# A change to a kernel

A Trainium2 kernel in raw Bass. Each change is traced through the code before it is run; then its result is given, and at the end why.

## The inputs

From the reference program:

~~~python
kernel_name = 'mk_gps_d1_gnn_r8_508ab7'
~~~

The reference program's inputs, by name, type and shape:

~~~text
x: float32 [1250, 1024]
src: int32 [20000]
dst: int32 [20000]
L0_gnn_W: float32 [1024, 1024]
L0_gnn_b: float32 [1024]
L0_mix_Wq: float32 [1024, 1024]
L0_mix_bq: float32 [1024]
L0_mix_Wk: float32 [1024, 1024]
L0_mix_bk: float32 [1024]
L0_mix_Wv: float32 [1024, 1024]
L0_mix_bv: float32 [1024]
L0_mix_Wo: float32 [1024, 1024]
L0_mix_bo: float32 [1024]
L0_mix_orf: float32 [256, 64]
L0_ffn_gate_w: float32 [8, 1024]
L0_ffn_gate_b: float32 [8]
L0_ffn_expert_w: float32 [8, 1024, 1024]
L0_ffn_expert_b: float32 [8, 1024]
~~~

## The kernel

This version passes the check below. Parts that the changes do not touch are left out, as marked.

~~~python
from contextlib import ExitStack
import concourse.bass as bass
from concourse import mybir
P = 128
N, D = 1250, 1024
TT = -(-N // P)
NP = TT * P
LAST = N - (TT - 1) * P
KT = D // P
CW = 512
NC = D // CW
H, DK, M = 16, 64, 256
# ... lines 13 to 43 left out
ds = bass.ds
def gps_layer(nc, x, dst_pairs, src_cols, dst_cols, wg, bg, wq, bq, wk, bk, wv, bv, wo, bo, orf,
              gate_w, gate_b, expert_w, expert_b, out):
    x2n_half = [nc.dram_tensor(f"x2n_half{c}", [NP, CW], F32, kind="Internal").ap() for c in range(NC)]
    h_half = nc.dram_tensor("h_half", [TT, P, CW], F32, kind="Internal").ap()
    rests = nc.dram_tensor("count_rests", [TT + 1, P, NP], F32R, kind="Internal").ap()
    y1 = nc.dram_tensor("y1_scratch", [NC, TT, P, CW], F32, kind="Internal").ap()
    ctx = ExitStack()
    with ctx:
        def sem(name):
            return ctx.enter_context(nc.semaphore(name))
        def keep(name, shape, dt, where=ctx):
            return where.enter_context(nc.sbuf_tensor(name, shape, dt))
# ... lines 57 to 89 left out
        xg = keep("xg", [P, NC, CW], F32, s0)
# ... lines 91 to 112 left out
        qf = keep("qf", [P, CW], F32, pb)
        sqf = keep("sqf", [P, CW], F32, pb)
# ... lines 115 to 164 left out
        pb.close()
        kvs = keep("kvs", [P, 2, MH, DK + 1], F32, pa)
        rec = keep("rec", [P, TT // 2], F32, pa)
        orfh = keep("orfh", [P, M], F32R, pa)
        orfl = keep("orfl", [P, M], F32R, pa)
        negr = keep("negr", [P, M], F32R, pa)
        pa.close()
        last_raw = ohs[:, 0:2, :].rearrange("p a n -> p (a n)").bitcast(F32)
        bg0 = ohs[:, 2:4, :].rearrange("p a n -> p (a n)").bitcast(F32)[:, 0:2 * QW].rearrange("p (s n) -> p s n", n=QW)
        wqh, wql = (wqh0, wqh1), (wql0, wql1)
        def counts(b):
            return ATf[:, b + 1, :] if b < TT - 1 else last_raw
        def xn_tile(t):
            return xn_low[:, t, :] if t < TT // 2 else xn_high[:, t - TT // 2, :]
# ... lines 179 to 187 stand in the diff
        xhat = keep("xhat", [P, 2, D], F32, pr)
        x2T = keep("x2T", [P, 2, KT, P], F32, pr)
        pr.close()
        mwh0 = keep("mwh0", [P, KT, D], F32R)
        pw = ExitStack()
        mraw = [keep(f"mraw{i}", [P, KT, D], F32, pw) for i in range(2)]
        pw.close()
        mwl0 = keep("mwl0", [P, KT, D], F32R)
        mwl1 = keep("mwl1", [P, KT, D], F32R)
        mwh, mwl = (mwh0, mwh1), (mwl0, mwl1)
        mth = keep("mth", [P, KT, P], F32R)
        mtl = keep("mtl", [P, KT, P], F32R)
        ybuf = keep("ybuf", [P, NC, CW], F32)
        ebb = keep("ebb", [P, D], F32)
        stats = keep("stats", [P, TT, NC, 6], F32)
# ... lines 203 to 236 left out
        here = keep("here", [P, NC], I32)
# ... lines 238 to 242 left out
        def bank(b, n=CW):
# ... lines 244 to 288 left out
        class Rows:
            def __init__(self, name, chunks):
                self.chunks = chunks
                self.raw, self.before = raw_in, 16 * (NQ * KT // 4)
                self.whigh = sem(f"{name}_whigh")
                self.wready = sem(f"{name}_wready")
                self.high = sem(f"{name}_high")
# ... lines 296 to 298 left out
        ro = Rows("ro", NC)
# ... lines 300 to 310 left out
        proj_done = sem("proj_done")
# ... lines 312 to 345 left out
        xg_ready = [sem(f"xg_ready{i}") for i in range(NC)]
# ... lines 347 to 349 left out
        mw_raw = [sem(f"mw_raw{k}") for k in range(KT)]
        mw_high = sem("mw_high")
# ... lines 352 to 354 left out
        y_copied = [sem(f"y_copied{c}") for c in range(NC)]
# ... lines 356 to 360 left out
        s_out = sem("s_out")
        block = ctx.enter_context(nc.Block())
        def apart(eng):
            eng.sem_inc(s_apart, 1)
        def tiles(eng, e):
            more = eng.value_load(cnti[0:1, 0, ds(e, 1)], min_val=1, max_val=TT - 1)
            begin = eng.value_load(cnti[0:1, 3, ds(e, 1)], min_val=0, max_val=MAXT - 1)
# ... lines 368 to 370 left out
        def pairs(eng, pair):
            with eng.Fori(0, KT - 1) as j:
                pair(nc.s_assert_within(j, 0, KT - 2, skip_runtime_bounds_check_because="the loop's bound"), False)
            pair(KT - 1, True)
        def experts(eng, expert):
            with eng.Fori(0, E // 2 - 1) as e2:
                for par in range(2):
                    expert(nc.s_assert_within(2 * e2 + par, 0, E - 3, skip_runtime_bounds_check_because="a pair below the last"), par, False)
            for par in range(2):
                expert(E - 2 + par, par, par == 1)
        def stored(i, n):
            return 16 * (n // RING + (i < n % RING))
        def graph_over(eng):
            eng.wait_ge(g_free, TILES)
            for i in range(RING):
                eng.wait_ge(g_out[i], stored(i, TILES))
        def rest_tiles(eng):
            eng.wait_ge(rest_count, 1)
            return eng.value_load(fixi[0:1, 0:1], min_val=1, max_val=TT * TT)
        def rest_tile(n):
            b = (n * 205) >> 11
# ... lines 392 to 397 stand in the diff
        def _(sp):
            sp.dma_start(dpi[:, :], dst_pairs).then_inc(s_edges[0], 16)
            sp.dma_start(sci[:, :], src_cols).then_inc(s_edges[1], 16)
            sp.dma_start(dci[:, :], dst_cols).then_inc(s_edges[2], 16)
            for t in range(TT):
                sp.dma_start(xn_tile(t), x[t * P:(t + 1) * P, :]).then_inc(s_x[t], 16)
            for i, b in enumerate((bk, bv, bq)):
                sp.dma_start(biasT[:, i, :], b).then_inc(s_bias[0], 16)
            for i in range(NQ * KT):
                q, k = i // KT, i % KT
                if i >= 4:
                    sp.wait_ge(w_ready, i - 3)
                sp.dma_start(raw_g[:, i % 4, :], wg[q // 2, k, :, (q % 2) * QW:(q % 2 + 1) * QW]).then_inc(raw_in[i % 4], 16)
            for i in range(SPILL, TILES):
                q, t = i // TT, i % TT
                if i == DEG_AT:
                    sp.wait_ge(at_done, TT)
# ... lines 415 to 428 stand in the diff
                    sp.wait_ge(g_out[u % RING], stored(u % RING, u))
                sp.dma_start(xrow[:, u % RING, :], x[t * P:(t + 1) * P, q * QW:(q + 1) * QW]).then_inc(g_x[u % RING], 16)
            def store_y(u):
                q, t = u // TT, u % TT
                sp.wait_ge(g_free, u + 1)
                sp.dma_start(y1[q // 2, t, :, (q % 2) * QW:(q % 2 + 1) * QW], xrow[:, u % RING, :]).then_inc(g_out[u % RING], 16)
            sp.wait_ge(tile_done, TILES)
            sp.wait_ge(h_bias, TT)
            sp.wait_ge(s_degcol, TT)
            sp.dma_start(bob[:, :], bo.broadcast_to([P, D])).then_inc(s_bias[4], 16)
            sp.wait_ge(rest_stored, 16 * (TT + 1))
            sp.wait_ge(rest_sum, TT)
            for u in range(4):
                load_x(u)
            for i in range(2):
                sp.wait_ge(h_stored[i], 16 * SPILL // 2)
            sp.dma_start(bg1[:, :, :], bg[:, CW:D].rearrange("a (s n) -> a s n", n=QW).broadcast_to([P, 2, QW])).then_inc(s_bias[3], 16)
# ... lines 446 to 448 left out
                if u + 4 < TILES:
                    load_x(u + 4)
                if u in (TT - 1, 2 * TT - 1):
                    i = u // TT
                    sp.wait_ge(g_done, u + 1)
                    sp.dma_start(hrf[:, i], h_half.rearrange("t p n -> p t n")[:, :, i * QW:(i + 1) * QW]).then_inc(h_loaded, 16)
                if u == TT + 4:
                    sp.wait_ge(a_w, START + 1)
                    sp.dma_start(hraw[:, :, :], wv[0]).then_inc(a_raw, 16)
            sp.wait_ge(g_done, TILES)
            sp.dma_start(qf[:, 0:M], orf).then_inc(a_orf, 16)
            sp.wait_ge(a_w, START + 2)
            sp.dma_start(hraw[:, :, :], wq[0]).then_inc(a_raw, 16)
            with sp.Fori(1, KT) as j:
# ... lines 463 to 475 stand in the diff
                    sp.dma_start(yrow[:, i, :], y1[0, ds(2 * g + i, 1)].rearrange("a p n -> (a p) n")).then_inc(o_y[i], 16)
            def load_slab(e, par, k):
                src = expert_w[e, k] if isinstance(e, int) else expert_w[ds(e, 1), k].rearrange("a p n -> (a p) n")
                sp.dma_start(mraw[par][:, k, :], src).then_inc(mw_raw[k], 16)
            def load_expert(e, par):
                for k in range(KT):
                    load_slab(e, par, k)
            def load_bias(e):
                sp.dma_start(ebb[:, :], expert_b[ds(e, 1)].broadcast_to([P, D])).then_inc(eb_ready, 16)
            def store_x2n(t):
                sp.wait_ge(s_xhat, t + 1)
# ... lines 487 to 505 stand in the diff
            sp.wait_ge(ro.high, NC * TT)
            sp.wait_ge(ro.free, NC * TT + 2)
# ... lines 508 to 517 stand in the diff
                if not (isinstance(e, int) and e >= E - 2):
                    sp.wait_ge(prod_done, T + 1)
                    load_expert(e + 2, par)
                if not last:
                    for c in range(NC):
                        sp.wait_ge(y_copied[c], T + 3)
                    load_bias(e + 1)
            sp.wait_ge(s_cnti, 1)
            experts(sp, expert)
            more, begin = tiles(sp, E - 1)
            sp.wait_ge(y_added, 16 * (begin + more + 1))
            apart(sp)
            sp.wait_ge(s_out, 16 * TT)
        @block.gpsimd
        def _(pool):
            g = nc.gpsimd
            g.memset(ident[:, :], 0.0).then_inc(s_const, 1)
            g.memset(eye[:, :], 0.0).then_inc(s_const, 1)
            g.memset(zero[:, :], 0.0).then_inc(s_const, 1)
# ... lines 537 to 556 left out
            pool.sem_inc(ro.free, 2)
            pool.sem_inc(proj_done, 6)
# ... lines 559 to 564 left out
            for c in range(NC):
# ... lines 566 to 574 left out
            def low_quarter(q):
                for k in range(KT):
                    i = KT * q + k
                    pool.wait_ge(w_high, i + 1)
                    g.tensor_tensor(wql[q % 2][:, k, :], raw_g[:, i % 4, :], wqh[q % 2][:, k, :].bitcast(F32),
                                    ALU.subtract).then_inc(w_ready, 1)
            def degrees(b):
# ... lines 582 to 585 left out
                g.tensor_tensor(counts(b).bitcast(F32R), counts(b), AT[:, b, :].bitcast(F32), ALU.subtract).then_inc(rest_made, 1)
# ... lines 587 to 603 left out
            def split_head(j, i):
                pool.wait_ge(proj_done, 9 * j + 3 * i)
# ... lines 606 to 609 left out
                g.tensor_tensor(hw[:, i, 1], hraw[:, :, :], hw[:, i, 0].bitcast(F32), ALU.subtract).then_inc(a_w, 1)
            rest_pool = rest_tiles(pool)
            def load_rest(b, t):
                g.dma_start(restb[:, :], rests[ds(b, 1), :, ds(t * P, P)].rearrange("a p n -> (a p) n")).then_inc(rest_ready, 16)
# ... lines 614 to 616 left out
            def add_rests(q):
                with pool.Fori(0, rest_pool) as n:
# ... lines 619 to 624 left out
                    g.dma_start(y1[q // 2, ds(t, 1), :, (q % 2) * QW:(q % 2 + 1) * QW].rearrange("a p n -> (a p) n"), resty[:, :],
                                accum_op=ALU.add).then_inc(rest_added, 16)
                    pool.wait_ge(rest_added, 16 * (k + 1))
                    pool.sem_inc(rest_over, 1)
            pool.wait_ge(rest_stored, 16 * (TT + 1))
            pool.wait_ge(s_bias[4], 16)
            load_rest(0, 0)
            for u in range(TILES):
                q = u // TT
                if u % TT == 4 and u > TT:
                    add_rests(q - 1)
                pool.wait_ge(g_x[u % RING], 16 * (u // RING + 1))
                g.tensor_tensor(xrow[:, u % RING, :], xrow[:, u % RING, :], bob[:, q * QW:(q + 1) * QW], ALU.add).then_inc(xb_ready, 1)
                if u in (TT, TT + 8):
                    split_head(0, (u - TT) // 8)
# ... lines 640 to 656 stand in the diff
            g.memset(tk[:, :, N:NP].bitcast(F32), 0.0).then_inc(a_cst, 1)
            g.memset(sk[:, :, N:NP].bitcast(F32), 0.0).then_inc(a_cst, 1)
            g.memset(qphi[:, :, N:NP], 1.0).then_inc(a_cst, 1)
            pool.wait_ge(a_orf, 16)
            g.tensor_copy(orfh[:, :], qf[:, 0:M]).then_inc(a_cst, 1)
            pool.wait_ge(a_cst, 6)
            g.tensor_tensor(orfl[:, :], qf[:, 0:M], orfh[:, :].bitcast(F32), ALU.subtract).then_inc(a_cst, 1)
            split_head(0, 2)
# ... lines 665 to 672 stand in the diff
                   allow_small_or_imprecise_dtypes=True).then_inc(s_route_const, 1)
            g.iota(tokhi[:, :], [[0, 2], [P, TT]], base=-FAR, channel_multiplier=0,
                   allow_small_or_imprecise_dtypes=True).then_inc(s_route_const, 1)
            g.iota(toklo[:, :], [[0, 1]], base=0, channel_multiplier=1,
                   allow_small_or_imprecise_dtypes=True).then_inc(s_route_const, 1)
            g.memset(inside[:, :, 1:TT], 1.0).then_inc(s_route_const, 1)
            g.memset(inside[:, :, 0:1], 0.0).then_inc(s_route_const, 1)
            g.memset(firsts[:, 0:1], 0.0).then_inc(s_route_const, 1)
            g.memset(upper[:, :], 1.0).then_inc(s_route_const, 1)
            g.iota(nums[:, :], [[1, P]], base=0, channel_multiplier=0,
                   allow_small_or_imprecise_dtypes=True).then_inc(s_route_const, 1)
            g.iota(starts[:, :], [[P, MAXT]], base=0, channel_multiplier=0,
                   allow_small_or_imprecise_dtypes=True).then_inc(s_route_const, 1)
            pool.wait_ge(s_route_const, 10)
            g.affine_select(out=upper[:, :], in_=upper[:, :], compare_op=ALU.is_gt, fill=0.0, base=0,
                            pattern=[[1, P]], channel_multiplier=-1).then_inc(s_route_const, 1)
            def low(k):
                pool.wait_ge(mw_high, k + 1)
                g.tensor_tensor(mwl0[:, k, :], mraw[0][:, k, :], mwh0[:, k, :].bitcast(F32),
                                ALU.subtract).then_inc(mw_ready, 1)
            for t in range(TT):
                pool.wait_ge(s_mean, t + 1)
# ... lines 695 to 703 stand in the diff
                apart(pool)
                g.tensor_copy(here[:, c:c + 1], slots[:, ds(T, 1)]).then_inc(here_ready, 1)
                pool.wait_ge(here_ready, 2 * T + c - 1)
                apart(pool)
                g.indirect_dma_start(xg[:, c, :], None, x2n_half[c][:, :],
                                     bass.IndirectOffsetOnAxis(ap=here[:, c:c + 1], axis=0)).then_inc(xg_ready[c], 16)
            pool.wait_ge(slots_ready, 1)
            pool.wait_ge(s_cnti, 1)
            for i in range(2):
                pool.wait_ge(x2n_stored[i], 16 * NC * TT // 2)
            for c in range(NC):
                g.indirect_dma_start(xg[:, c, :], None, x2n_half[c][:, :],
                                     bass.IndirectOffsetOnAxis(ap=slots[:, 0:1], axis=0)).then_inc(xg_ready[c], 16)
            def aim(T):
                apart(pool)
                g.tensor_copy(there[:, :], target[:, ds(T, 1)]).then_inc(there_ready, 1)
            def add_tile(T):
                pool.wait_ge(y_scaled, NC * (T + 1))
# ... lines 722 to 737 left out
            pool.wait_ge(s_out, 16 * TT)
            add_tile(0)
            with pool.Fori(2, begin + more + 1) as T:
# ... lines 741 to 747 left out
        def _(act):
# ... lines 749 to 758 left out
            def high_quarter(q):
                for k in range(KT):
# ... lines 761 to 764 left out
                    a.activation(wqh[q % 2][:, k, :], raw_g[:, i % 4, :], ACT.Copy).then_inc(w_high, 1)
# ... lines 766 to 768 left out
            def keep_block(b):
# ... lines 770 to 777 left out
                a.activation(AT[:, b, :], of, ACT.Copy)
                a.activation(counts(b), of, ACT.Copy).then_inc(at_evac, 1)
# ... lines 780 to 785 left out
            for i in range(2 * TT):
                t, k0 = i // 2, 4 * (i % 2)
                act.wait_ge(xt_done, i + 1)
                a.activation(xh[:, k0:k0 + 4, t * P:(t + 1) * P],
                             bank(3 + i % 4).rearrange("p (k n) -> p k n", k=4), ACT.Copy).then_inc(xt_high, 1)
            high_quarter(1)
            for i in range(TILES):
# ... lines 793 to 799 left out
                if i == TILES - 1:
                    act.wait_ge(s_dis, 1)
                    high_scaled(0)
                act.wait_ge(tile_done, i + 1)
                if i < SPILL:
                    to = hrf[:, q, t, :]
                else:
                    to = spill[:, i % 2, :]
                    if i >= SPILL + 2:
                        act.wait_ge(h_stored[i % 2], 16 * ((i - SPILL) // 2))
                a.activation(to, bank(7 - i % 2, QW), ACT.Copy).then_inc(tile_evac, 1)
            for q in range(1, NQ):
                high_scaled(q)
            def high_tile(r, src, p, at):
# ... lines 814 to 822 stand in the diff
                    for p in range(2):
                        act.wait_ge(r.done, TT * c + 2 * g + p + 1)
                        high_tile(r, src, p, ds(P * (2 * g + 2 + p), P))
                for p in range(2):
                    act.wait_ge(r.done, TT * c + TT - 1 + p)
                    high_tile(r, src, p, slice(p * P, (p + 1) * P))
            act.wait_ge(a_cst, 7)
            act.wait_ge(s_bias[0], 48)
            act.wait_ge(xt_low, 2 * TT)
            def project(j, i, wi):
                c0, n = THIRDS[i % 3]
                act.wait_ge(proj_done, 6 + 9 * j + 3 * wi + i % 3 + 1)
                act.wait_ge(t_done, START + 6 * j + i)
                act.wait_ge(sq_ready, START + 6 * j + i)
                act.wait_ge(s_done, START + 6 * j + i)
                apart(act)
                a.activation(qf[:, 0:n], bank(i % 3, n), ACT.Identity,
                             bias=biasT[:, wi, ds(j, 1)]).then_inc(qf_ready, 1)
# ... lines 841 to 844 left out
                a.activation(sk[0:64, 0, c0:c0 + n], sqf[0:64, 0:n], ACT.Copy)
                a.activation(sk[64:128, 1, c0:c0 + n], sqf[64:128, 0:n], ACT.Copy).then_inc(s_hi, 1)
            def pair(j, last):
                act.wait_ge(aux_done, START + 12 * j)
                for i in range(3):
                    c0, n = THIRDS[i]
                    act.wait_ge(proj_done, 6 + 9 * j + 3 + i + 1)
                    apart(act)
                    a.activation(vT[:, c0:c0 + n], bank(i, n), ACT.Identity,
                                 bias=biasT[:, 1, ds(j, 1)]).then_inc(vt_ready, 1)
# ... lines 855 to 879 left out
            high_start(ro, attnT)
            high_pass(ro, attnT, 0)
            def high(e, k, par):
                act.wait_ge(mw_raw[k], 16 * (e + 1))
                if not isinstance(e, int):
                    apart(act)
                a.activation(mwh[par][:, k, :], mraw[par][:, k, :], ACT.Copy).then_inc(mw_high, 1)
            def x2_turned(t):
                for h in range(2):
                    act.wait_ge(x2t_done, 2 * t + h + 1)
                    if t >= 2:
                        act.wait_ge(lg_done, t - 1)
                    a.activation(x2T[:, t % 2, 4 * h:4 * h + 4, :],
                                 bank((2 * t + h) % 4).rearrange("p (k n) -> p k n", k=4), ACT.Copy).then_inc(x2t_evac, 1)
            for t in range(TT):
                if t < TT - 2:
                    act.wait_ge(ro.done, TT + t + 1)
# ... lines 897 to 908 stand in the diff
            def prepare(T, h):
                act.wait_ge(mt_trans, START + 2 * T + h + 1)
                if not isinstance(T, int):
                    apart(act)
                a.activation(mth[:, 4 * h:4 * h + 4, :], bank(4 + h).rearrange("p (k n) -> p k n", k=4),
                             ACT.Copy).then_inc(mt_high, 1)
            def scale(T):
                for c in range(NC):
                    act.wait_ge(y_copied[c], T + 3)
                    apart(act)
                    a.mul(ybuf[:, c, :], ybuf[:, c, :], gate[:, ds(T, 1)]).then_inc(y_scaled, 1)
            def expert(e, par, last):
                more, begin = tiles(act, e)
                with act.Fori(0, more) as i:
# ... lines 923 to 925 left out
                if not last:
                    for h in range(2):
# ... lines 928 to 930 left out
                        for k in range(4 * h, 4 * h + 4):
                            high(e + 1, k, 1 - par)
# ... lines 933 to 939 left out
        def _(dve):
# ... lines 941 to 965 left out
            link(v.tensor_tensor(rng[:, 1, :], extr[0:1, 0:TT], rng[:, 0, :], ALU.subtract))
# ... lines 967 to 970 left out
            link(v.tensor_tensor(rng[:, 3, :], rng[:, 2, :], rng[:, 1, :], ALU.subtract))
            v.tensor_copy(rngi[:, :, :], rng[:, :, :]).then_inc(s_rng, 1)
            dve.wait_ge(s_rng, 1)
            def one_hots(b):
# ... lines 975 to 977 left out
                with dve.Fori(0, count) as i:
                    at = nc.s_assert_within(first + i, 0, PAIRS - 1, skip_runtime_bounds_check_because="first + count is at most PAIRS")
                    side = dve.snap((begin + i) & 1)
                    for p in range(2):
                        col = 2 * at + p
                        dve.wait_ge(oh_free, 2 * (begin + i) + p + 1)
                        v.tensor_scalar(ohd[:, ds(2 * side + p, 1), :].rearrange("p a n -> p (a n)"),
                                        iota[:, b * P:(b + 1) * P], dc[:, ds(col, 1)], None, ALU.is_equal)
                        v.tensor_scalar(ohs[:, ds(2 * side + p, 1), :].rearrange("p a n -> p (a n)"), iota[:, :],
                                        sc[:, ds(col, 1)], None, ALU.is_equal).then_inc(oh_ready, 1)
            one_hots(0)
            for i in range(2 * TT):
                t, k0 = i // 2, 4 * (i % 2)
                dve.wait_ge(xt_high, i + 1)
                v.tensor_tensor(xl[:, k0:k0 + 4, t * P:(t + 1) * P], bank(3 + i % 4).rearrange("p (k n) -> p k n", k=4),
                                xh[:, k0:k0 + 4, t * P:(t + 1) * P].bitcast(F32), ALU.subtract).then_inc(xt_low, 1)
            for b in range(1, TT):
                one_hots(b)
            def low_scaled(q, b):
                dve.wait_ge(h_hi, TT * q + b + 1)
                v.scalar_tensor_tensor(out=hr[:, q % 2, b, :], in0=hrf[:, q % 2, b, :], scalar=dis[:, b:b + 1],
                                       in1=hh[:, q % 2, b, :].bitcast(F32), op0=ALU.mult, op1=ALU.subtract).then_inc(h_lo, 1)
# ... lines 1000 to 1019 left out
            def take_rests(q):
                with dve.Fori(0, rest_dve) as n:
# ... lines 1022 to 1025 left out
                    v.tensor_scalar(resty[:, :], bank(3, QW), dis[:, ds(at, 1)], None, ALU.mult).then_inc(rest_taken, 1)
            for u in range(TILES):
                q, t = u // TT, u % TT
                if t == 1 and q:
                    take_rests(q - 1)
                dve.wait_ge(g_done, u + 1)
                dve.wait_ge(xb_ready, u + 1)
                v.scalar_tensor_tensor(out=xrow[:, u % RING, :], in0=bank(4 + u % 4, QW), scalar=dis[:, t:t + 1],
                                       in1=xrow[:, u % RING, :], op0=ALU.mult, op1=ALU.add).then_inc(g_free, 1)
                for b in range(TT):
                    if q in (1, 2) and t == 2 + b * 7 // TT:
                        if b == 0:
                            dve.wait_ge(s_bias[3], 32)
                            dve.wait_ge(h_loaded, 16 * q)
                        v.tensor_tensor(hrf[:, q - 1, b, :], hrf[:, q - 1, b, :], bg1[:, q - 1, :], ALU.add).then_inc(h_bias, 1)
                        low_scaled(q + 1, b)
            take_rests(NQ - 1)
# ... lines 1043 to 1053 stand in the diff
                        T = TT * c + 2 * g + p
                        lows(r, src, T + 1, (p + 1) % 2, ds(P * (2 * g + p + 1), P))
                        dve.wait_ge(r.done, T + 1)
                        finish(c, 2 * g + p, p, T, g)
                for p in range(2):
                    t = TT - 2 + p
                    T = TT * c + t
                    lows(r, src, T + 1, (p + 1) % 2, slice((TT - 1) * P, NP) if p == 0 else slice(0, P))
                    dve.wait_ge(r.done, T + 1)
                    finish(c, t, p, T, TT // 2 - 1)
            dve.wait_ge(a_cst, 7)
            def stack(j, i):
                c0, n = THIRDS[i % 3]
                dve.wait_ge(qf_ready, 3 + 6 * j + i + 1)
# ... lines 1068 to 1071 left out
                v.tensor_tensor(tk[64:128, 0, c0:c0 + n], qf[0:64, 0:n], tk[0:64, 0, c0:c0 + n].bitcast(F32), ALU.subtract)
                v.tensor_tensor(tk[0:64, 1, c0:c0 + n], qf[64:128, 0:n], tk[64:128, 1, c0:c0 + n].bitcast(F32),
                                ALU.subtract).then_inc(t_done, 1)
                dve.wait_ge(s_hi, 6 * j + i + 1)
                v.tensor_tensor(sk[64:128, 0, c0:c0 + n], sqf[0:64, 0:n], sk[0:64, 0, c0:c0 + n].bitcast(F32), ALU.subtract)
                v.tensor_tensor(sk[0:64, 1, c0:c0 + n], sqf[64:128, 0:n], sk[64:128, 1, c0:c0 + n].bitcast(F32),
                                ALU.subtract).then_inc(s_done, 1)
            def pair(j, last):
# ... lines 1080 to 1111 left out
                for i, (t0, nt) in enumerate(((0, 3), (3, 3), (6, 2), (8, 2))):
                    if not last and i % 2 == 1:
                        stack(j + 1, i // 2)
                    dve.wait_ge(aux_done, START + 12 * j + 8 + i + 1)
                    v.tensor_copy(attnT[:, ds(j, 1), t0 * P:(t0 + nt) * P].rearrange("p a n -> p (a n)"),
                                  bank(6 + i % 2, nt * P)).then_inc(aux_evac, 1)
                if not last:
                    stack(j + 1, 2)
            for i in range(3):
                stack(0, i)
            pairs(dve, pair)
            def finish_residual(c, t, p, T, g):
                dve.wait_ge(o_y[p], 16 * (TT // 2 * c + g + 1))
                half = x2[:, ds(t, 1), ds(c * CW, CW)].rearrange("p a n -> p (a n)")
                v.tensor_tensor(half, bank(6 + p), yrow[:, p, :], ALU.add).then_inc(ro.free, 1)
                dve.wait_ge(ro.free, T + 3)
# ... lines 1128 to 1134 stand in the diff
                if t >= 2:
                    dve.wait_ge(x2t_done, 2 * (t - 1))
                    dve.wait_ge(x2n_stored[t % 2], 16 * NC * (t // 2))
                v.tensor_scalar(xhat[:, t % 2, :], x2[:, t, :], aggr[:, t, 0:1], rstd[:, t:t + 1], ALU.subtract,
                                ALU.mult).then_inc(s_xhat, 1)
            def choose(t):
                dve.wait_ge(lg_done, t + 1)
                v.tensor_tensor(lg[:, t, :], bank(4 + t % 2, E), gb[:, :], ALU.add).then_inc(lg_taken, 1)
                dve.wait_ge(lg_taken, t + 1)
                link(v.max(mx[:, t, :], lg[:, t, :]))
                link(v.max_index(ix[:, t, :], mx[:, t, :], lg[:, t, :]))
            dve.wait_ge(s_bias[6], 16)
            for t in range(TT):
                p = t % 2
                if t < TT - 1:
                    lows(ro, attnT, TT + t + 1, 1 - p, slice(P * (t + 1), P * (t + 2)))
                dve.wait_ge(ro.done, TT + t + 1)
                dve.wait_ge(o_y[p], 16 * (TT // 2 + t // 2 + 1))
                v.tensor_tensor(x2[:, t, CW:D], bank(6 + p), yrow[:, p, :], ALU.add).then_inc(ro.free, 1)
                dve.wait_ge(ro.free, TT + t + 3)
                v.bn_stats(stats[:, t, 1, :], x2[:, t, CW:D]).then_inc(s_stats, 1)
# ... lines 1156 to 1168 left out
            v.tensor_tensor(gd[:, 0, :], mx[:, :, 1:2].rearrange("p t a -> p (t a)"),
                            mx[:, :, 0:1].rearrange("p t a -> p (t a)"), ALU.subtract).then_inc(s_gd, 1)
# ... lines 1171 to 1242 left out
            link(v.tensor_tensor(grest[:, 0, :], gates, gpart[:, 0, :], ALU.subtract))
            link(v.tensor_copy(gpart[:, 1, :], grest[:, 0, :]))
            link(v.tensor_tensor(grest[:, 1, :], grest[:, 0, :], gpart[:, 1, :], ALU.subtract))
# ... lines 1246 to 1248 left out
            def prepare(T, h):
                dve.wait_ge(mt_high, 2 * T + h + 1)
                v.tensor_tensor(mtl[:, 4 * h:4 * h + 4, :], bank(4 + h).rearrange("p (k n) -> p k n", k=4),
                                mth[:, 4 * h:4 * h + 4, :].bitcast(F32), ALU.subtract).then_inc(mt_low, 1)
            def copy_out(T, e):
                for c in range(NC):
# ... lines 1255 to 1257 left out
                    v.tensor_tensor(ybuf[:, c, :], PB[:, ds((T & 1) * D + c * CW, CW)], ebb[:, c * CW:(c + 1) * CW],
                                    ALU.add).then_inc(y_copied[c], 1)
            def expert(e, par, last):
                more, begin = tiles(dve, e)
                with dve.Fori(0, more) as i:
# ... lines 1263 to 1265 left out
                if not last:
                    for h in range(2):
# ... lines 1268 to 1270 left out
                        for k in range(4 * h, 4 * h + 4):
                            dve.wait_ge(mw_high, KT * (e + 1) + k + 1)
                            v.tensor_tensor(mwl[1 - par][:, k, :], mraw[1 - par][:, k, :],
                                            mwh[1 - par][:, k, :].bitcast(F32), ALU.subtract).then_inc(mw_ready, 1)
# ... lines 1275 to 1288 left out
        def _(pe):
# ... lines 1290 to 1296 left out
            def graph_block(b):
# ... lines 1298 to 1306 left out
                with pe.Fori(0, count) as i:
                    side = pe.snap((begin + i) & 1)
                    for p in range(2):
                        pe.wait_ge(oh_ready, 2 * (begin + i) + p + 1)
                        for c0, n in CHUNKS:
                            ins = mm(PB[:, 1536 * s + c0:1536 * s + c0 + n],
                                     ohd[:, ds(2 * side + p, 1), :].rearrange("p a n -> p (a n)"),
                                     ohs[:, ds(2 * side + p, 1), c0:c0 + n].rearrange("p a n -> p (a n)"),
# ... lines 1315 to 1355 left out
            def multiply_rests(q):
                with pe.Fori(0, rest_pe) as n:
# ... lines 1358 to 1361 left out
                    mm(bank(3, QW), restb[:, :], hh[:, q % 2, ds(b, 1), :].rearrange("p a n -> p (a n)"),
                       start=True, stop=True).then_inc(rest_done, 1)
            for u in range(TILES):
                q, t = u // TT, u % TT
                if t == 1 and q:
                    multiply_rests(q - 1)
                at = slice(t * P, (t + 1) * P)
                if u >= 4:
                    pe.wait_ge(g_free, u - 3)
                elif u == 2:
                    pe.wait_ge(tile_evac, TILES)
                o = bank(4 + u % 4, QW)
                for b in range(TT):
                    pe.wait_ge(h_lo, TT * q + b + 1)
                    mm(o, AT[:, b, at], hh[:, q % 2, b, :], start=(b == 0), stop=False)
# ... lines 1377 to 1389 stand in the diff
                ins.then_inc(r.done, 1)
            def project(j, wi, after=None):
                pe.wait_ge(a_w, START + 3 * j + wi + 1)
                for i, (c0, n) in enumerate(THIRDS):
                    if wi == 0:
                        pe.wait_ge(qf_ready, 6 * j + i + 1)
                    elif wi == 1:
                        pe.wait_ge(qf_ready, 3 + 6 * j + i + 1)
                    else:
                        pe.wait_ge(vt_ready, 3 * j + i + 1)
                    for k in range(KT):
                        mm(bank(i, n), hw[:, wi, 0, k, :], xh[:, k, c0:c0 + n], start=(k == 0), stop=False)
                        mm(bank(i, n), hw[:, wi, 0, k, :], xl[:, k, c0:c0 + n], start=False, stop=False)
                        ins = mm(bank(i, n), hw[:, wi, 1, k, :], xh[:, k, c0:c0 + n], start=False, stop=(k == KT - 1))
                    ins.then_inc(proj_done, 1)
                    if after:
                        after(i)
            def pair(j, last):
# ... lines 1408 to 1425 left out
                def key_values(h):
# ... lines 1427 to 1429 left out
                    for m in range(MH):
                        for t in range(TT):
                            n = LAST if t == TT - 1 else P
# ... lines 1433 to 1479 left out
                    pe.wait_ge(aux_evac, 12 * j + 8 + i + 1)
                    for q in range(nt):
                        ins = nc.tensor.transpose(bank(6 + i % 2)[:, q * P:(q + 1) * P], att[:, t0 + q, :], ident[:, :])
                    ins.then_inc(aux_done, 1)
                if last:
                    for i in range(4):
                        turn(i)
                else:
                    def turns(i):
                        for q in range(2 * i, min(2 * i + 2, 4)):
                            turn(q)
                    project(j + 1, 0, turns)
            project(0, 0)
            pe.wait_ge(a_cst, 7)
# ... lines 1494 to 1500 stand in the diff
                    pe.wait_ge(lg_taken, t - 1)
                for k in range(KT):
                    ins = mm(bank(4 + t % 2, E), x2T[:, t % 2, k, :], gw[:, k, :], start=(k == 0), stop=(k == KT - 1))
                ins.then_inc(lg_done, 1)
            def turn_x2(t):
                pe.wait_ge(s_xhat, t + 1)
                for h in range(2):
                    if t >= 2:
                        pe.wait_ge(x2t_evac, 2 * t + h - 3)
                    for q in range(4):
                        k = 4 * h + q
                        ins = nc.tensor.transpose(bank((2 * t + h) % 4)[:, q * P:(q + 1) * P], xhat[:, t % 2, k * P:(k + 1) * P], ident[:, :])
# ... lines 1513 to 1519 stand in the diff
                    logits(t - 3)
            logits(TT - 3)
            turn_x2(TT - 2)
            logits(TT - 2)
            turn_x2(TT - 1)
            logits(TT - 1)
            pe.wait_ge(s_both, 1)
            whole, rest = slice(0, TT - 1), TT - 1
            for b, left in ((0, upper), (1, ones)):
                mm(bank(b, (TT - 1) * E), left[:, :], both[:, whole, :].rearrange("p t e -> p (t e)"), start=True, stop=True)
                ins = mm(bank(b)[:, rest * E:TT * E], left[0:LAST, :], both[0:LAST, rest, :], start=True, stop=True)
            ins.then_inc(route_done, 1)
            for i in range(2 * TT):
                if i % TT == 0:
                    pe.wait_ge(slot_hot, 3 + i // TT)
                n = LAST if i % TT == TT - 1 else P
# ... lines 1536 to 1538 left out
            def gates(i0):
                pe.wait_ge(slot_hot, 7)
                for i in range(i0, i0 + TT):
                    n = LAST if i % TT == TT - 1 else P
# ... lines 1543 to 1546 left out
            def transposes(T, h):
                pe.wait_ge(xg_ready[h], 16 * (T + 1))
                if not isinstance(T, int):
# ... lines 1550 to 1554 left out
            def tile(T, e, par):
                for c in range(NC):
                    pe.wait_ge(y_copied[c], T + 1)
                apart(pe)
                y = [PB[:, ds((T & 1) * D + c * CW, CW)] for c in range(NC)]
                for h in range(2):
                    pe.wait_ge(mt_low, 2 * T + h + 1)
                    for k in range(4 * h, 4 * h + 4):
                        pe.wait_ge(mw_ready, KT * e + k + 1)
                        for c in range(NC):
                            mm(y[c], mth[:, k, :], mwh[par][:, k, c * CW:(c + 1) * CW], start=(k == 0), stop=False)
                            mm(y[c], mth[:, k, :], mwl[par][:, k, c * CW:(c + 1) * CW], start=False, stop=False)
                        for c in range(NC):
                            ins = mm(y[c], mtl[:, k, :], mwh[par][:, k, c * CW:(c + 1) * CW], start=False, stop=(k == KT - 1))
# ... lines 1569 to 1571 left out
            def expert(e, par, last):
                more, begin = tiles(pe, e)
                with pe.Fori(0, more + 1) as i:
# ... lines 1575 to 1581 left out
_INS = ["x", "dst_pairs", "src_cols", "dst_cols", "wg", "bg", "wq", "bq", "wk", "bk", "wv", "bv", "wo", "bo", "orf",
        "gate_w", "gate_b", "expert_w", "expert_b"]
def kernel(**inputs):
# ... lines 1585 to 1588 left out
    def chunks(w):
        return w.reshape(KT, P, NC, CW).transpose(2, 0, 1, 3)
# ... lines 1591 to 1598 left out
    arrays = {
# ... lines 1600 to 1603 left out
        "wg": chunks(a["L0_gnn_W"].T),
# ... lines 1605 to 1608 left out
        "wo": chunks(a["L0_mix_Wo"].T),
# ... lines 1610 to 1625 left out
~~~

## The check

Each version is built for the chip and then run in the instruction-level simulator with its race detector on. The run must end, and the outputs must be finite and agree with the reference within bounds. A version can fail by a data race, a semaphore race, a deadlock, NaN or inf, wrong values, a read of memory that it has not written, or a refusal by the build. The simulator fills memory that was never written with NaN and refuses most reads of bytes that still belong to an earlier tile. The race detector takes semaphore waits and drains, with what follows from them, as order. Queue order serves between TensorE's matmuls and transposes, except in the row-tile case below; on another engine it does not order a compute instruction's write after an earlier compute instruction's read, whatever the distance. It also counts as data races, when nothing orders them, two engines on one PSUM bank and 32-partition quadrant, reads included; two matmuls from different row tiles of one tiling mode into one bank and quadrant; and two Pool instructions in which different Q7 cores both read or both write the same 16 partitions, the cores being counted from each operand's start partition. A wait on an engine's compute instruction covers its earlier compute instructions. Most reads of SBUF or PSUM bytes last written under another tensor's name are refused, padding included.

## Change 1, to the kernel above

~~~diff
--- before.py
+++ after.py
@@ -179,9 +179,12 @@
         pa.close()
         x2 = keep("x2", [P, TT, D], F32)
         pr = ExitStack()
-        wh = keep("wh", [P, 2, KT, CW], F32R, pr)
-        wl = keep("wl", [P, 2, KT, CW], F32R, pr)
+        wh0 = keep("wh0", [P, KT, CW], F32R, pr)
         raw = keep("raw", [P, 4, CW], F32, pr)
+        wl0 = keep("wl0", [P, KT, CW], F32R, pr)
+        wh1 = keep("wh1", [P, KT, CW], F32R, pr)
+        wl1 = keep("wl1", [P, KT, CW], F32R, pr)
+        wh, wl = (wh0, wh1), (wl0, wl1)
         sth = keep("sth", [P, 2, KT, P], F32R, pr)
         stl = keep("stl", [P, 2, KT, P], F32R, pr)
         yrow = keep("yrow", [P, 2, CW], F32, pr)
@@ -392,6 +395,8 @@
             return block_of(b), block_of(n - TT * b)
         def block_of(i):
             return nc.s_assert_within(i, 0, TT - 1, skip_runtime_bounds_check_because="n is below TT * TT, and 205 / 2048 is a tenth for it")
+        def products_over(eng):
+            eng.wait_ge(proj_done, 6 + 9 * KT)
         def attention_over(eng):
             eng.wait_ge(aux_evac, 12 * KT + 2)
         @block.sync
@@ -415,14 +420,12 @@
                     sp.dma_start(bg0, bg[:, 0:CW].rearrange("a (s n) -> a s n", n=QW).broadcast_to([P, 2, QW])).then_inc(s_bias[3], 16)
                 sp.wait_ge(tile_evac, i + 1)
                 sp.dma_start(h_half[t, :, (q % 2) * QW:(q % 2 + 1) * QW], spill[:, i % 2, :]).then_inc(h_stored[i % 2], 16)
-            def load_weights(r, w):
-                for i in range(4):
-                    sp.dma_start(raw[:, i, :], w[i // KT, i % KT]).then_inc(r.raw[i], 16)
-                with sp.Fori(1, r.chunks * KT // 4) as g:
-                    for i in range(4):
-                        sp.wait_ge(r.wready, 4 * g - 3 + i)
-                        s = 4 * g + i
-                        sp.dma_start(raw[:, i, :], w.rearrange("c k p n -> (c k) p n")[ds(s, 1)].rearrange("a p n -> (a p) n")).then_inc(r.raw[i], 16)
+            def load_weights(r, w, c):
+                for k in range(KT):
+                    i = KT * c + k
+                    if i >= 4:
+                        sp.wait_ge(r.wready, i - 3)
+                    sp.dma_start(raw[:, i % 4, :], w[c, k]).then_inc(r.raw[i % 4], 16)
             def load_x(u):
                 q, t = u // TT, u % TT
                 if u >= RING:
@@ -463,13 +466,15 @@
                 for i, w in enumerate((wk, wv, wq)):
                     sp.wait_ge(a_w, START + 3 * j + i)
                     sp.dma_start(hraw[:, :, :], w[ds(j, 1)].rearrange("a p k n -> (a p) k n")).then_inc(a_raw, 16)
+            products_over(sp)
+            load_weights(ro, wo, 0)
             attention_over(sp)
             sp.wait_ge(rests_over, 1)
             sp.dma_start(gw[:, :, :], gate_w).then_inc(s_bias[5], 16)
             sp.dma_start(gb[:, :], gate_b.broadcast_to([P, E])).then_inc(s_bias[6], 16)
             for i in range(2):
                 sp.dma_start(yrow[:, i, :], y1[0, i]).then_inc(o_y[i], 16)
-            load_weights(ro, wo)
+            load_weights(ro, wo, 1)
             with sp.Fori(1, TT // 2) as g:
                 for i in range(2):
                     sp.wait_ge(ro.free, 2 * g + 1 + i)
@@ -487,19 +492,21 @@
                 for c in range(NC):
                     sp.dma_start(x2n_half[c][t * P:(t + 1) * P, :],
                                  xhat[:, t % 2, c * CW:(c + 1) * CW]).then_inc(x2n_stored[t % 2], 16)
+                n = LAST if t == TT - 1 else P
+                sp.dma_start(out[t * P:t * P + n, :], x2[0:n, t, :]).then_inc(s_out, 16)
             for t in range(TT):
                 sp.wait_ge(ro.free, TT + t + 1)
                 sp.dma_start(yrow[:, t % 2, :], y1[1, t]).then_inc(o_y[t % 2], 16)
                 if t == 1:
                     sp.wait_ge(ro.done, TT)
-                    for k in range(KT // 2):
+                    for k in range(2):
                         load_slab(0, 0, k)
                 if t >= 2:
                     store_x2n(t - 2)
             load_bias(0)
             store_x2n(TT - 2)
             sp.wait_ge(ro.done, NC * TT)
-            for k in range(KT // 2, KT):
+            for k in range(2, KT):
                 load_slab(0, 0, k)
             store_x2n(TT - 1)
             sp.wait_ge(ro.low, NC * TT)
@@ -508,10 +515,9 @@
             sp.wait_ge(x2t_done, 2 * TT)
             for i in range(2):
                 sp.wait_ge(x2n_stored[i], 16 * NC * TT // 2)
+            for c in range(NC):
+                sp.wait_ge(xg_ready[c], 16)
             load_expert(1, 1)
-            for t in range(TT):
-                n = LAST if t == TT - 1 else P
-                sp.dma_start(out[t * P:t * P + n, :], x2[0:n, t, :]).then_inc(s_out, 16)
             def expert(e, par, last):
                 more, begin = tiles(sp, e)
                 T = tile_of(begin + more)
@@ -640,17 +646,14 @@
             add_rests(NQ - 1)
             pool.wait_ge(rest_ready, 16 * (NQ * rest_pool + 1))
             pool.sem_inc(rests_over, 1)
-            def split_weights(r):
-                pool.wait_ge(r.wready, KT)
+            def split_weights(r, c):
                 for k in range(KT):
-                    split_slab(r, 1, k)
+                    split_slab(r, c, k)
             def split_slab(r, c, k):
-                cp = c % 2 if isinstance(c, int) else c & 1
                 pool.wait_ge(r.raw[k % 4], r.before + 16 * (2 * c + k // 4 + 1))
-                g.tensor_copy(wh[:, ds(cp, 1), k, :].rearrange("p a n -> p (a n)"), raw[:, k % 4, :]).then_inc(r.whigh, 1)
+                g.tensor_copy(wh[c][:, k, :], raw[:, k % 4, :]).then_inc(r.whigh, 1)
                 pool.wait_ge(r.whigh, KT * c + k + 1)
-                g.tensor_tensor(wl[:, ds(cp, 1), k, :].rearrange("p a n -> p (a n)"), raw[:, k % 4, :],
-                                wh[:, ds(cp, 1), k, :].rearrange("p a n -> p (a n)").bitcast(F32), ALU.subtract).then_inc(r.wready, 1)
+                g.tensor_tensor(wl[c][:, k, :], raw[:, k % 4, :], wh[c][:, k, :].bitcast(F32), ALU.subtract).then_inc(r.wready, 1)
             graph_over(pool)
             g.memset(negr[:, :].bitcast(F32), -1.0).then_inc(a_cst, 1)
             g.memset(vt[:, :, :, DK:DK + 1], 1.0).then_inc(a_cst, 1)
@@ -665,8 +668,9 @@
             with pool.Fori(0, KT - 1) as j:
                 for i in range(3):
                     split_head(j + 1, i)
+            split_weights(ro, 0)
             attention_over(pool)
-            split_weights(ro)
+            split_weights(ro, 1)
             g.iota(iota8[:, :, :], [[0, TT], [1, E]], base=0, channel_multiplier=0,
                    allow_small_or_imprecise_dtypes=True).then_inc(s_route_const, 1)
             g.iota(thr[:, :, :], [[0, E], [P, TT]], base=P, channel_multiplier=0,
@@ -695,9 +699,9 @@
                 g.tensor_scalar(varx[:, t:t + 1], aggr[:, t, 1:2], EPS_LN, None, ALU.add).then_inc(s_rstd2, 1)
                 pool.wait_ge(s_rstd2, 2 * t + 1)
                 g.tensor_tensor(rstd[:, t:t + 1], varx[:, t:t + 1], mhalf[:, t:t + 1], ALU.pow).then_inc(s_rstd2, 1)
-                if TT - 1 > t >= TT - 5:
+                if TT - 3 > t >= TT - 5:
                     low(t - (TT - 5))
-            for k in range(KT // 2, KT):
+            for k in range(2, KT):
                 low(k)
             def gather_half(T, c):
                 pool.wait_ge(mt_trans, START + 2 * T - 1 + c if c else START + 2 * T - 1)
@@ -814,9 +818,6 @@
                 a.activation(sth[:, p], src[:, :, at], ACT.Copy).then_inc(r.high, 1)
             def high_start(r, src):
                 high_tile(r, src, 0, slice(0, P))
-                for k in range(KT):
-                    act.wait_ge(r.raw[k % 4], r.before + 16 * (k // 4 + 1))
-                    a.activation(wh[:, 0, k, :], raw[:, k % 4, :], ACT.Copy).then_inc(r.whigh, 1)
                 high_tile(r, src, 1, slice(P, 2 * P))
             def high_pass(r, src, c):
                 with act.Fori(0, TT // 2 - 1) as g:
@@ -897,12 +898,12 @@
                     high_tile(ro, attnT, t % 2, slice(P * (t + 2), P * (t + 3)))
                 if t >= 2:
                     x2_turned(t - 2)
-                if TT - 1 > t >= TT - 5:
+                if TT - 3 > t >= TT - 5:
                     high(0, t - (TT - 5), 0)
             x2_turned(TT - 2)
-            for k in range(KT // 2, KT):
+            for k in range(2, KT):
                 high(0, k, 0)
-                if k == KT // 2 + 1:
+                if k == KT // 2 - 1:
                     x2_turned(TT - 1)
             act.wait_ge(s_gd, 1)
             a.activation(gd[:, 1, :], gd[:, 0, :], ACT.Exp).then_inc(s_ge, 1)
@@ -1043,11 +1044,6 @@
             def lows(r, src, T, p, at):
                 dve.wait_ge(r.high, T + 1)
                 v.tensor_tensor(stl[:, p], src[:, :, at], sth[:, p].bitcast(F32), ALU.subtract).then_inc(r.low, 1)
-            def first_slabs(r):
-                for k in range(KT):
-                    dve.wait_ge(r.whigh, k + 1)
-                    v.tensor_tensor(wl[:, 0, k, :], raw[:, k % 4, :], wh[:, 0, k, :].bitcast(F32),
-                                    ALU.subtract).then_inc(r.wready, 1)
             def row_pass(r, src, finish, c):
                 with dve.Fori(0, TT // 2 - 1) as g:
                     for p in range(2):
@@ -1128,7 +1124,6 @@
                 v.bn_stats(stats[:, ds(t, 1), ds(c, 1), :].rearrange("p t c s -> p (t c s)"), half).then_inc(s_stats, 1)
             attention_over(dve)
             lows(ro, attnT, 0, 0, slice(0, P))
-            first_slabs(ro)
             row_pass(ro, attnT, finish_residual, 0)
             def normalize(t):
                 dve.wait_ge(s_rstd2, 2 * t + 2)
@@ -1377,13 +1372,12 @@
                     ins = mm(o, AT[:, b, at], hr[:, q % 2, b, :], start=False, stop=(b == TT - 1))
                 ins.then_inc(g_done, 1)
             multiply_rests(NQ - 1)
-            def row_tile(r, c, cp, T, p):
+            def row_tile(r, c, T, p):
                 pe.wait_ge(r.low, T + 1)
                 pe.wait_ge(r.free, T + 1)
                 for k in range(KT):
                     pe.wait_ge(r.wready, KT * c + k + 1)
-                    high = wh[:, ds(cp, 1), k, :].rearrange("p a n -> p (a n)")
-                    lowr = wl[:, ds(cp, 1), k, :].rearrange("p a n -> p (a n)")
+                    high, lowr = wh[c][:, k, :], wl[c][:, k, :]
                     mm(bank(6 + p), sth[:, p, k, :], high, start=(k == 0), stop=False)
                     mm(bank(6 + p), sth[:, p, k, :], lowr, start=False, stop=False)
                     ins = mm(bank(6 + p), stl[:, p, k, :], high, start=False, stop=(k == KT - 1))
@@ -1494,7 +1488,7 @@
             pairs(pe, pair)
             with pe.Fori(0, TT // 2) as g:
                 for p in range(2):
-                    row_tile(ro, 0, 0, 2 * g + p, p)
+                    row_tile(ro, 0, 2 * g + p, p)
             def logits(t):
                 pe.wait_ge(x2t_evac, 2 * t + 2)
                 if t >= 2:
@@ -1513,7 +1507,7 @@
                     ins.then_inc(x2t_done, 1)
             pe.wait_ge(s_bias[5], 16)
             for t in range(TT):
-                row_tile(ro, 1, 1, TT + t, t % 2)
+                row_tile(ro, 1, TT + t, t % 2)
                 if t >= 2:
                     turn_x2(t - 2)
                 if t >= 3:
~~~

### Trace

1. Hunks in order.
- Layout: `wh`/`wl` pairs become `wh0`, `raw`, `wl0`, `wh1`, `wl1`.
- `products_over` is added, waiting for `proj_done` 6 + 9*KT.
- SP `load_weights(r, w, c)` is unrolled. Chunk 0 goes before `attention_over(sp)`, chunk 1 after the first `yrow` loads.
- `store_x2n` now also stores `out` (`s_out`). Early expert slabs are 0 and 1 instead of 0 to 3. The later `out` loop is gone and `xg_ready[c]` is awaited before `load_expert(1, 1)`.
- Pool splits both chunks, chunk 0 before `attention_over(pool)`. `low` runs at two values of t, then k = 2..7.
- ACT loses the chunk 0 rounding, and `high` follows the new slab split.
- DVE loses `first_slabs`. PE `row_tile` indexes `wh[c]`, `wl[c]` with no `cp`.

2. Layout in KiB from the base of `pr`. KT = 8, CW = 512, so a weight half is 8*512*4 = 16 KiB. Now `wh0` is 0-16, `raw` 16-24, `wl0` 24-40, `wh1` 40-56, `wl1` 56-72, `sth` 72-80, `stl` 80-88, `yrow` 88-92, `xhat` 92-100, `x2T` 100-108. The old sum before `sth` was 32 + 32 + 8 = 72, so nothing after moves and space does not grow. The expert overlay is `mwh0` 0-32, `mraw[0]` 32-64 (`mwl0` on the same bytes) and `mraw[1]` 64-96.

3. Do early slabs hit live weights? Slab k of `mraw[0]` is 32+4k to 36+4k. Slabs 0 and 1 are 32-40, inside `wl0`. SP loads them at t = 1 after `sp.wait_ge(ro.done, TT)`, when the ten chunk 0 tiles are finished, and PE waited `wready` 8, so Pool's writes are behind too. Slabs 2 to 5 lie on `wh1` and 6, 7 on `wl1`; SP loads them after `ro.done` 20. The old limit of four slabs would now have hit `wh1`, which the new limit of 2 avoids.

4. `mwh0` slab k is 4k to 4k+4. ACT writes slabs 0 and 1 (0-8, `wh0`) at t = 5 and 6, after `mw_raw[0]` and `mw_raw[1]`, hence after `ro.done` 10. Slabs 4 and 5 fall on `raw`, and 6 and 7 on the start of `wl0`; each waits its `mw_raw[k]`, behind `ro.done` 20. Closed through `act.wait_ge(mw_raw[k], 16 * (e + 1))`.

5. Slab counts. `TT - 3 > t >= TT - 5` gives t = 5, 6, so k = 0, 1 on ACT and Pool alike; `range(2, KT)` gives 2..7. `mw_high` rises 1..8 in slab order and Pool's `low(k)` waits k+1. `k == KT // 2 - 1` is k = 3, reached in range(2, 8), so `x2_turned(9)` runs exactly once.

6. Does ACT waiting for slabs 2 and 3 before `x2_turned(9)` close a cycle? SP loads them after `store_x2n(8)` and `ro.done` 20. `store_x2n(8)` needs `s_xhat` 9; `normalize(8)` needs `x2t_done` 14 and tiles 0, 2, 4, 6 stored, with SP past those. `ro.done` 20 needs the last row tile, whose high part ACT made at t = 7. Neither needs `x2_turned(9)`. No cycle.

7. `raw` ring, first trips: i = 0..3 load without a wait. i = 4 waits `wready` 1, the subtract of slab 0, which follows the copy that Pool awaited through `whigh`. i = 8 (chunk 1, slot 0) waits `wready` 5, slab 4's subtract in slot 0. The last, i = 15, waits 12, which is slab 11 in slot 3. Each slot is reloaded only after its last reader.

8. Counts on `r.raw`: the `wg` loads gave NQ*KT/4 = 8 increments per slot, and `before` is that times 16. If NQ is 4 (D/QW with two QW per CW), it is 128. Chunk 0, k = 0 waits 144, k = 4 waits 160; chunk 1, k = 0 waits 176, k = 7 waits 192 on slot 3. Each slot gets four new DMAs, ending at 192. The Trainium skill (DMA: Bandwidth & Descriptors) warns that two DMAs in flight on one semaphore can meet a wait jointly; step 7 keeps one in flight per slot, so that warning does not apply.

9. `whigh` and `wready` formerly had ACT or DVE incrementing the first eight; now only Pool does, in order 1..16. PE waits KT*c + k + 1, giving 1..8 for chunk 0 and 9..16 for chunk 1. The deleted `pool.wait_ge(r.wready, KT)` ordered Pool behind DVE's increments; with one incrementer it is not needed.

10. Operands: Pool's `tensor_copy` into F32R `wh[c][:, k, :]` and subtract with a bitcast are SBUF only, legal for Pool, with all operands starting at partition 0. Different Q7 cores do not meet on the same partitions. The same-engine read of `wh` is behind `whigh`.

11. Is `proj_done` 78 reached, and is it the end of the products? Pool adds 6 at the start. PE adds 3 per `project`, three weights per j over eight j: 72. 6 + 72 = 78, the last value, so every PE read of `xh`, `xl`, `hw` is behind it. The last pair has no next `project`. The wait cannot be met early.

12. What lies under the early 40 KiB (`wh0`, `raw`, `wl0`) while the last pair still runs? `x2` takes TT*D*4 = 40 KiB at the base of `pa`, then these three take exactly 40 KiB. `xh` and `xl` each hold KT*NP*4 = 40 KiB, so this block fits `xl` if `xh` and `xl` open `pa`. The declarations are in left-out lines and settle this; no printed line shows a buffer of the last pair there. `xl` is read only in `project` among the printed lines, before `proj_done` 78. Pool's writes follow its wait on `r.raw`, which SP started after 78.

13. SP now loads `raw` before `rests_over`. Could a rest buffer be pending? SP has passed `a_w` waits of the last j, incremented by Pool after `pool.wait_ge(rest_ready, ...)` in its program. The rest work is behind the load anyway.

14. Deadlock around the early split: SP's i = 4 needs Pool's split of slab 0. Pool gets there after `split_head(7, 2)`, needing `proj_done` 9*7 + 6 = 69 and the last `hraw`, already issued by SP. Attention needs neither SP nor Pool afterwards in the printed lines. Then SP's chunk 1 needs Pool past `attention_over`, which DVE provides.

15. Chunk 1 writes 40-72 from Pool after `attention_over(pool)`, `aux_evac` 98, DVE's last evacuation. PE's last transposes and earlier DVE work are behind it. `sth` and `stl` have not moved. DVE's `lows` still waits `r.high` 1.

16. `out` stores: `store_x2n(t)` waits `s_xhat` t+1, an instruction on DVE after both halves of `x2[:, t]` were written. `x2` is not rewritten in printed lines. Sizes: nine of 128 rows and one of 98 make 1250. `s_out` still totals 160, and Pool's `pool.wait_ge(s_out, 16 * TT)` precedes `add_tile(0)`, so accumulates follow the stores.

17. The new `xg_ready[c]` 16 wait: the T = 0 gathers need `slots_ready`, `s_cnti` and `x2n_stored`, the last already issued by SP. The routing needs `x2T`, logits and ACT's `Exp`, which follows slabs 2..7, loaded before. None needs expert 1. Later gathers wait `mt_trans`, set by PE after it saw 16, so no other increment meets this wait.

18. Ranking: no certain fault was found. The riskiest access is the early SP write of `raw` with Pool's `wh0`/`wl0` over `pa` bytes; `eng.wait_ge(proj_done, 6 + 9 * KT)` closes it for projection operands, and the exact 40 KiB match supports that they are what lies there. The remaining doubt is the unprinted placement, whose failure would be a race. The forecast is that the check is met.

Verdict before the run: it passes the check (chance of passing: 82 in 100).

### Result

The version failed with a semaphore race.

~~~text
SemaphoreRace: SP (I-563) increments semaphore 232:mw_raw0 from 32 to 48 and is not ordered after Activation (I-2765)'s wait for it >= 32, which can be met by SP (I-508) (incremented it to 32) and also by this update: on hardware the wait may pass after either.
~~~

## Trying a fix

Each expert load adds 16 to `mw_raw[0]`: expert 0 makes 16, `load_expert(1, 1)` (I-508) makes 32, and expert 2, loaded in `expert(0, ...)` (I-563), makes 48. ACT's wait for 32 belongs to `high(1, 0, 1)`. I-563 waits for `prod_done` of expert 0's last tile, which needs neither that ACT wait nor expert 1's weights. Formerly the `out` stores followed I-508 on SP; Pool's wait for `s_out` 160, then a gather and PE's products, likely carried its completion to SP. Moving the stores into `store_x2n` removed that. Later experts have `load_bias(e + 1)` behind each load instead. A repair can order expert 2's increments after expert 1's, for all eight `mw_raw[k]`. SP can wait for them itself, and the stores stay early.

~~~diff
--- before.py
+++ after.py
@@ -519,4 +519,6 @@
                 sp.wait_ge(xg_ready[c], 16)
             load_expert(1, 1)
+            for k in range(KT):
+                sp.wait_ge(mw_raw[k], 32)
             def expert(e, par, last):
                 more, begin = tiles(sp, e)
~~~

SP sees all eight counts at 32 before it issues expert 2, so each increment to 48 follows the increments that ACT's wait counts. The new waits name DMAs that SP has already issued, which need no engine, so they close no cycle; no count or space changes. The remaining risk is another order that the moved `out` stores used to supply, or a later expert with few tiles whose order through the bias load fails. Chance of passing: 85 in 100.

The patched version passed the check.

The pass confirms that waiting for all eight `mw_raw[k]` to reach 32 before the expert loop removes the reported race; the patched version was not run on a chip. It cures the fault and keeps the early `out` stores. It gives up SP entering the loop while expert 1's slabs land. That the `out` stores gave the earlier protection through Pool rests on left-out lines, and the passing run does not test it. Loads of later experts still have no direct wait; one inside `expert` would give them that order whatever the number of tiles.

## Why change 1 failed

The deciding rule is the detector's: an increment that a wait did not count is safe when it is ordered after the wait, or after the increments that the wait counted. The Trainium skill (DMA: Bandwidth & Descriptors) agrees: two DMAs in flight on one semaphore can fill each other's count. A chip could then let ACT round an expert 1 slab not fully landed. How often that would happen was not measured.

The trace in hindsight. Step 16 stopped short: "`s_out` still totals 160, and Pool's `pool.wait_ge(s_out, 16 * TT)` precedes `add_tile(0)`". It checked the stores' total and their order before accumulates, and did not ask what stood before the removed `out` loop on SP's queue.

Step 8 applied the shared-semaphore warning to `r.raw` only. No step counted `mw_raw` past expert 0. The values 16, 32 and 48 for experts 0, 1 and 2, set beside `sp.wait_ge(prod_done, T + 1)` and ACT's `16 * (e + 1)`, show that SP did not await expert 1's load. `load_bias(0)` comes before that load, so waits on `eb_ready` for it do not cover the load either.

Step 17 tested the new `xg_ready` wait for a cycle, but that wait stands before `load_expert(1, 1)` and cannot order its completion. Step 18 was false where it said "The remaining doubt is the unprinted placement": the fault lay in the reuse of `mw_raw`, which it did not rank, and its forecast of a pass was wrong.

To carry over. When stores are moved ahead of loads on one DMA queue, list the waits on those stores' semaphore and check what else they covered. For each load semaphore reused afterwards, find what orders the next load's increments after the consumer's wait, or after the increments that this wait counts.
